# A change to a kernel

A Trainium2 kernel in raw Bass. Each change is traced through the code before it is run; then its result is given, and at the end why.

## The inputs

From the reference program:

~~~python
kernel_name = 'mk_gnn_preln_d1_gnn_r8_0395eb'
_drawn_inputs = setup_inputs
def setup_inputs(seed: int=0):
    np.random.seed(seed)
    _w = jnp.asarray
    def _rec_inputs():
        import jax
        import jax.numpy as jnp
        _gk = jax.random.key(seed)
        x = -0.000202 + 1 * jax.random.normal(jax.random.fold_in(_gk, 1), (12500, 64), jnp.float32)
        src = jax.random.randint(jax.random.fold_in(_gk, 2), (400000,), 0, 12500, jnp.int32)
        dst = jax.random.randint(jax.random.fold_in(_gk, 3), (400000,), 0, 12500, jnp.int32)
        _o = jnp.argsort(dst, stable=True)
        src = src[_o]
        dst = dst[_o]
        edge_attr_64 = -5.16925e-05 + 1.00005 * jax.random.normal(jax.random.fold_in(_gk, 12), (400000, 64), jnp.float32)
        return (x, src, dst, edge_attr_64)
    x, src, dst, edge_attr_64 = _rec_inputs()
    def _L0_gnn_setup():
        import jax, jax.numpy as jnp
        import numpy as np
        N_NODES = 12500
        N_EDGES = 200000
        N_GRAPHS = 256
        NODE = 64
        EDGE = 64
        GLOB = 64
        HID = 64
        def _lin_init(key, fan_in, fan_out):
            kw, kb = jax.random.split(key)
            bound = 1.0 / np.sqrt(fan_in)
            W = jax.random.uniform(kw, (fan_in, fan_out), minval=-bound, maxval=bound, dtype=jnp.float32)
            b = jax.random.uniform(kb, (fan_out,), minval=-bound, maxval=bound, dtype=jnp.float32)
            return (W, b)
        key = jax.random.key(seed)
        ks = jax.random.split(key, 9)
        x = jax.random.normal(ks[0], (N_NODES, NODE), dtype=jnp.float32)
        edge_index = jax.random.randint(ks[1], (2, N_EDGES), 0, N_NODES, dtype=jnp.int32)
        edge_attr = jax.random.normal(ks[2], (N_EDGES, EDGE), dtype=jnp.float32)
        u = jax.random.normal(ks[3], (N_GRAPHS, GLOB), dtype=jnp.float32)
        batch = jnp.sort(jax.random.randint(ks[4], (N_NODES,), 0, N_GRAPHS, dtype=jnp.int32))
        W1a, b1a = _lin_init(ks[5], NODE + EDGE, HID)
        W1b, b1b = _lin_init(ks[6], HID, HID)
        W2a, b2a = _lin_init(ks[7], NODE + HID + GLOB, HID)
        W2b, b2b = _lin_init(ks[8], HID, NODE)
        return {'x': x, 'edge_index': edge_index, 'edge_attr': edge_attr, 'u': u, 'batch': batch, 'W1a': W1a, 'b1a': b1a, 'W1b': W1b, 'b1b': b1b, 'W2a': W2a, 'b2a': b2a, 'W2b': W2b, 'b2b': b2b}
    _L0_gnn_all = _L0_gnn_setup()
    _L0_gnn_in = {k: v for k, v in _L0_gnn_all.items() if k in ('u', 'W1a', 'b1a', 'W1b', 'b1b', 'W2a', 'b2a', 'W2b', 'b2b')}
    del _L0_gnn_all
    return {'x': x, 'src': src, 'dst': dst, 'edge_attr_64': edge_attr_64, 'L0_gnn_u': _L0_gnn_in['u'], 'L0_gnn_W1a': _L0_gnn_in['W1a'], 'L0_gnn_b1a': _L0_gnn_in['b1a'], 'L0_gnn_W1b': _L0_gnn_in['W1b'], 'L0_gnn_b1b': _L0_gnn_in['b1b'], 'L0_gnn_W2a': _L0_gnn_in['W2a'], 'L0_gnn_b2a': _L0_gnn_in['b2a'], 'L0_gnn_W2b': _L0_gnn_in['W2b'], 'L0_gnn_b2b': _L0_gnn_in['b2b']}
def setup_inputs(seed=0):
    import zlib
    import numpy as np
    out = dict(_drawn_inputs(seed))
    spreads = {}
    factors = {'edge_attr_64': 5.505, 'L0_gnn_b1a': 8.0, 'L0_gnn_b1b': 4.402}
    for name, (base, spread) in spreads.items():
        noise = np.random.default_rng([zlib.crc32(name.encode()), seed]).standard_normal(out[name].shape)
        drawn = base * np.exp(spread * noise) if base else spread * noise
        out[name] = jnp.asarray(drawn.astype(out[name].dtype))
    for name, factor in factors.items():
        out[name] = (out[name] * factor).astype(out[name].dtype)
    return out
~~~

## The kernel

This version passes the check below. Parts that the changes do not touch are left out, as marked.

~~~python
from contextlib import ExitStack
import numpy as np
import concourse.bass as bass
from concourse import mybir
from concourse.alu_op_type import AluOpType as ALU
F32 = mybir.dt.float32
I32 = mybir.dt.int32
ACT = mybir.ActivationFunctionType
AX = mybir.AxisListType
ALPHA = 1.6732632423543772
LAM = 1.0507009873554805
EPS = 1e-5
D = 64
NODES = 12500
NP, NT = 125, 100
SPLIT = 112
EDGES = 400000
TILE = 128
TILES = EDGES // TILE
GT = 5
CG = 5
CHUNK_TILES = GT * CG
CHUNKS = TILES // CHUNK_TILES
GROUPS = TILES // GT
CE = CHUNK_TILES * TILE
RAW = 2
RING = 2 * CG
WIN = 32
WIDE = 512
WIDES = -(-NODES // WIDE)
ACC_COLS = WIDES * WIDE
BANK = 512
LT = 20
LCHUNKS = NT // LT
QT = 4
M = NODES // CHUNKS
assert M * CHUNKS == NODES and M <= 128
def build(nc, x, src_t, dst_t, dst_first, edge_t, u0, W1a, b1a, W1bT, b1b, W2a, b2a, W2b, b2b, out):
    P_dram = nc.dram_tensor("message_table", (NODES, D), F32, kind="Internal").ap()
    h_dram = nc.dram_tensor("normed", (NODES, D), F32, kind="Internal").ap()
    with ExitStack() as ctx:
        def sb(name, shape, dt=F32):
            return ctx.enter_context(nc.sbuf_tensor(name, shape, dt))
        def sem(name):
            return ctx.enter_context(nc.semaphore(name))
# ... lines 46 to 48 left out
        P_st = sb("P_st", [NP, 2, LT, D])
        hT = sb("hT", [128, 2, QT // 2 * 128])
        stat = sb("stat", [128, 2, 4, LT])
        acc = sb("acc", [128, ACC_COLS])
        dstl = sb("dstl", [128, TILES])
        base_i = sb("base_i", [128, GROUPS], I32)
        due_i = sb("due_i", [128, GROUPS], I32)
        ea = [sb(f"ea{b}", [128, CE]) for b in range(2)]
        idx = [sb(f"idx{b}", [128, CHUNK_TILES], I32) for b in range(2)]
        G = sb("G", [128, RING, GT * D])
        Z = sb("Z", [128, 2, GT * D])
        E = sb("E", [128, 2, GT * D])
        S = sb("S", [128, CG, GT, D + 1])
        hot = sb("hot", [128, CG, GT, WIN])
        iota_i = sb("iota_i", [128, WIDE], I32)
        iota = sb("iota", [128, WIDE])
# ... lines 65 to 67 left out
        warm = sb("warm", [128, 1])
        zero = sb("zero", [128, 1])
        one = sb("one", [128, 1])
        inside = sb("inside", [128, 1])
        late = sb("late", [128, 1])
        flag = sb("flag", [1, 2], I32)
        flag_f = sb("flag_f", [1, 1])
        kv = sb("kv", [128, 1])
        W_pair = sb("W_pair", [128, 128])
        b1a_rows = sb("b1a_rows", [128, D])
        W_edge = sb("W_edge", [D, D])
        W_h = sb("W_h", [D + 1, D])
        W_mean = sb("W_mean", [D + 1, D + 1])
        W_out = sb("W_out", [D + 1, D])
        W2m = sb("W2m", [D, D])
        W2g = sb("W2g", [D, D])
        W2b_s = sb("W2b_s", [D, D])
        W1bT_s = sb("W1bT_s", [D, D])
        b1b_s = sb("b1b_s", [D, 1])
        L_mean = sb("L_mean", [D, D + 1])
        L_u0 = sb("L_u0", [D, D + 1])
        L_one = sb("L_one", [D, D + 1])
# ... lines 90 to 101 left out
        ps = ctx.enter_context(nc.psum_tensor("ps", [128, 8, BANK], F32))
        def z_ps(par):
            return ps[:, par, 0:GT * D]
        def agg_ps(par):
            return ps[0:D + 1, 2 + par, 0:WIN]
        u_ps = ps[0:D + 1, 7, 0:D]
        wm_ps = ps[0:D + 1, 7, D:2 * D]
        wo_ps = ps[0:D + 1, 7, 2 * D:3 * D]
        in_ps = ps[0:1, 6, 0:1]
        x_in = [sem(f"x_in{k}") for k in range(LCHUNKS)]
        w_first = sem("w_first")
        w_in = sem("w_in")
        dst_in = sem("dst_in")
        base_in = sem("base_in")
        iota_ok = sem("iota_ok")
        ident_ok = sem("ident_ok")
        clear_ok = sem("clear_ok")
        acc_clear = sem("acc_clear")
# ... lines 120 to 130 left out
        p_ps_ok = sem("p_ps_ok")
        p_copied = sem("p_copied")
        p_out = [sem(f"p_out{b}") for b in range(2)]
        h_out = sem("h_out")
        wprep_ok = sem("wprep_ok")
        small_ok = sem("small_ok")
# ... lines 137 to 155 left out
        slow_z = sem("slow_z")
# ... lines 157 to 163 left out
            def __init__(self, pre):
                self.hT_ps = sem(pre + "hT_ps")
                self.hT = sem(pre + "hT")
                self.tot = sem(pre + "tot")
                self.yz = sem(pre + "yz")
                self.y1 = sem(pre + "y1")
                self.er = sem(pre + "er")
                self.v = sem(pre + "v")
                self.vT_ps = sem(pre + "vT_ps")
                self.vT = sem(pre + "vT")
                self.o_ps = sem(pre + "o_ps")
                self.o = sem(pre + "o")
        nd = NodeSems("node_")
        ag = NodeSems("again_")
        node_step = sem("node_step")
        hx_in = [sem(f"hx_in{b}") for b in range(2)]
        o_out = [sem(f"o_out{b}") for b in range(2)]
        again_go = sem("again_go")
        again_hx = sem("again_hx")
        again_out = sem("again_out")
        x_v = x.rearrange("(p t) d -> p (t d)", t=NT)
        P_v = P_dram.rearrange("(p t) d -> p (t d)", t=NT)
        h_v = h_dram.rearrange("(p t) d -> p (t d)", t=NT)
        N_W = 10 * 16
        PARTS = ((0, SPLIT), (SPLIT, NP))
        ln_chunks = [(NP, x_sb[0:NP, k * LT * D:(k + 1) * LT * D].rearrange("p (t d) -> p t d", d=D), LT, False)
                     for k in range(LCHUNKS)]
        ln_chunks += [(128, raw[:, t:min(t + LT, RAW * CHUNK_TILES), :], min(LT, RAW * CHUNK_TILES - t), True)
                      for t in range(0, RAW * CHUNK_TILES, LT)]
        units, first_unit = [], []
        for k, (_, _, n, _) in enumerate(ln_chunks):
            first_unit.append(len(units))
            units += [(k, t, min(QT, n - t)) for t in range(0, n, QT)]
        first_unit.append(len(units))
        TABLE_UNITS = first_unit[LCHUNKS]
        def load_x(eng, chunks):
            for k in chunks:
                for a, b in PARTS:
                    eng.dma_start(x_sb[a:b, k * LT * D:(k + 1) * LT * D], x_v[a:b, k * LT * D:(k + 1) * LT * D]
                                  ).then_inc(x_in[k], 16)
        block = ctx.enter_context(nc.Block())
        @block.sync
        def _(sp):
            def load_idx(c, par):
                sp.dma_start(idx[par][:, :], src_t[:, bass.ds(c * CHUNK_TILES, CHUNK_TILES)]).then_inc(idx_in[par], 16)
            def load_edges(c, par):
                sp.dma_start(ea[par][0:D, :], edge_t[bass.ds(c, 1), :, :].rearrange("c d e -> (c d) e")
                             ).then_inc(ea_in[par], 16)
            def load_nodes(m, par, signal):
                for j, t in enumerate((h_dram, x)):
                    sp.dma_start(hx[:, par, j, :], t[bass.ds(m * M, M), :]).then_inc(signal, 16)
            for c in range(RAW):
                load_idx(c, c)
            load_x(sp, range(2, LCHUNKS))
            sp.wait_ge(clear_ok, 1)
            for dst_ap, src_ap in ((W_pair[0:D, 0:D], W1a[0:D, :]), (W_pair[D:2 * D, D:2 * D], W1a[0:D, :]),
                                   (b1a_rows[:, :], b1a.broadcast_to((128, D)))):
                sp.dma_start(dst_ap, src_ap).then_inc(w_first, 16)
            for dst_ap, src_ap in (
                (W_h[0:D, :], W2a[0:D, :]), (W_h[D:D + 1, :], b2a),
                (L_u0[:, D:D + 1], u0), (W2g[:, :], W2a[2 * D:3 * D, :]), (W_edge[:, :], W1a[D:2 * D, :]),
                (W2m[:, :], W2a[D:2 * D, :]), (W1bT_s[:, :], W1bT), (b1b_s[:, :], b1b), (W2b_s[:, :], W2b),
                (W_out[D:D + 1, :], b2b),
            ):
                sp.dma_start(dst_ap, src_ap).then_inc(w_in, 16)
            sp.dma_start(base_i[:, :], dst_first.broadcast_to((128, GROUPS))).then_inc(base_in, 16)
            sp.dma_start(dstl[:, :].bitcast(I32), dst_t).then_inc(dst_in, 16)
            load_edges(0, 0)
            load_edges(1, 1)
            for k in range(LCHUNKS):
                cols = slice(k * LT * D, (k + 1) * LT * D)
                sp.wait_ge(h_ok, k + 1)
                for a, b in PARTS:
                    sp.dma_start(h_v[a:b, cols], x_sb[a:b, cols]).then_inc(h_out, 16)
                sp.wait_ge(p_copied, first_unit[k + 1])
                for a, b in PARTS:
                    sp.dma_start(P_v[a:b, cols], P_st[a:b, k % 2, :, :].rearrange("p t d -> p (t d)")
                                 ).then_inc(p_out[k % 2], 16)
            def step(c, par, n, waits=True, next_idx=True):
                if next_idx:
                    if waits:
                        sp.wait_ge(g_in[(1 - par) * CG + CG - 1], n * (16 * GT))
                    load_idx(c + 1, 1 - par)
                sp.wait_ge(z_ok, (c - 1) * CG)
                load_edges(c, par)
                if waits:
                    sp.wait_ge(nd.o, c - 3)
                load_nodes(c - 2, par, hx_in[par])
            sp.wait_ge(raw_in[0], 16 * CHUNK_TILES)
            load_idx(2, 0)
            sp.wait_ge(raw_in[1], 16 * CHUNK_TILES)
            load_idx(3, 1)
            sp.wait_ge(h_out, LCHUNKS * 32)
            step(2, 0, 0, waits=False, next_idx=False)
            sp.wait_ge(g_in[CG - 1], 16 * GT)
            load_idx(4, 0)
            step(3, 1, 0, waits=False, next_idx=False)
# ... lines 261 to 284 left out
        def _(pool):
            def gather(dst_rows, table, par, tile, signal):
                pool.indirect_dma_start(dst_rows, None, table,
                                        bass.IndirectOffsetOnAxis(idx[par][:, tile:tile + 1], 0)).then_inc(signal, 16)
            nc.gpsimd.memset(ident[:, :], 0.0).then_inc(ident_ok, 1)
            pool.wait_ge(ident_ok, 1)
            nc.gpsimd.affine_select(out=ident[:, :], in_=ident[:, :], compare_op=ALU.not_equal, fill=1.0, base=0,
                                    pattern=[[-1, 128]], channel_multiplier=1).then_inc(ident_ok, 1)
            for c in range(RAW):
                pool.wait_ge(idx_in[c], 16)
                for t in range(CHUNK_TILES):
                    gather(raw[:, c * CHUNK_TILES + t, :], x, c, t, raw_in[c])
            nc.gpsimd.iota(iota_i[:, :], [[1, WIDE]], base=0, channel_multiplier=0).then_inc(iota_ok, 1)
            nc.gpsimd.iota(due_i[:, :], [[M, CHUNKS], [0, CG]], base=-M, channel_multiplier=0).then_inc(iota_ok, 1)
            pool.wait_ge(p_out[0], 32 * ((LCHUNKS + 1) // 2))
            pool.wait_ge(p_out[1], 32 * (LCHUNKS // 2))
            def gather_chunk(c, par, loads, first=False):
                pool.wait_ge(idx_in[par], loads * 16)
                pool.sem_inc(slot_taken, 1)
                for q in range(CG):
                    if not first:
                        pool.wait_ge(zg_ok, c * CG + (q + 1 - RING))
                        pool.sem_inc(slot_taken, 1)
                    s = par * CG + q
                    for t in range(GT):
                        gather(G[:, s, t * D:(t + 1) * D], P_dram, par, q * GT + t, g_in[s])
            gather_chunk(2, 0, 2, first=True)
            gather_chunk(3, 1, 2, first=True)
            with pool.Fori(0, (CHUNKS - 5) // 2) as i:
                gather_chunk(i * 2 + 4, 0, i + 3)
                gather_chunk(i * 2 + 5, 1, i + 3)
            gather_chunk(CHUNKS - 1, 0, (CHUNKS + 1) // 2)
            pool.wait_ge(flag_ok, 1)
            with pool.If(pool.value_load(flag[0:1, 0:1], min_val=0, max_val=2 * EDGES) != 0):
                with pool.Fori(0, TILES) as t:
                    pool.wait_ge(slow_tile, t + 1)
                    pool.wait_ge(slow_idx, (t + 1) * 16)
                    pool.sem_inc(slow_step, 1)
                    gather(G[:, 0, 0:D], P_dram, 0, 0, slow_g)
        @block.scalar
        def _(act):
# ... lines 326 to 328 left out
            load_x(act, range(0, 2))
            act.wait_ge(clear_ok, 1)
            nc.scalar.activation(warm[:, :], eps[:, :], ACT.Sqrt)
            def square(k):
                rows, tiles, n, _ = ln_chunks[k]
                act.wait_ge(xc_ok, k + 1)
                if k >= 2:
                    act.wait_ge(var_ok, k - 1)
                nc.scalar.activation(sq[0:rows, k % 2, 0:n, :], tiles, ACT.Square).then_inc(sq_ok, 1)
            def deviation(k):
                rows, _, n, _ = ln_chunks[k]
                act.wait_ge(var_ok, k + 1)
                nc.scalar.activation(stat[0:rows, k % 2, 2, 0:n], stat[0:rows, k % 2, 1, 0:n], ACT.Sqrt, bias=eps[0:rows, :],
                                     scale=1.0 / D).then_inc(std_ok, 1)
            def copy_hT(n):
                k, _, nt = units[n]
                act.wait_ge(hT_ps_ok, n + 1)
                if n >= 2:
                    act.wait_ge(p_ps_ok, n - 1)
                used = nt // 2 * ln_chunks[k][0]
                nc.scalar.copy(hT[:, n % 2, 0:used], ps[:, n % 2, 0:used]).then_inc(hT_ok, 1)
            square(0)
            deviation(0)
            part = ACC_COLS // LCHUNKS
            for k in range(len(ln_chunks)):
                for j, n in enumerate(range(first_unit[k], first_unit[k + 1])):
                    copy_hT(n)
                    if k + 1 < len(ln_chunks):
                        if j == 0:
                            square(k + 1)
                        if j == 2:
                            deviation(k + 1)
                if k < LCHUNKS:
                    nc.scalar.copy(acc[:, k * part:(k + 1) * part], zero[:, :].broadcast_to((128, part))
                                   ).then_inc(acc_clear, 1)
            def exp_relu(c, par, q, first=False):
                slot = (par + q) % 2
                act.wait_ge(zg_ok, c * CG + (q + 1))
                if not (first and q < 2):
                    act.wait_ge(s_ok, c * CG + (q - 1))
                nc.scalar.activation(E[:, slot, :], Z[:, slot, :], ACT.Exp, bias=ln_alpha[:, :])
                nc.scalar.activation(Z[:, slot, :], Z[:, slot, :], ACT.Relu).then_inc(er_ok, 1)
            def node_hT(m, w):
                act.wait_ge(w.hT_ps, m + 1)
                nc.scalar.copy(nhT[0:D, :], ps[0:D, 4, 0:M]).then_inc(w.hT, 1)
            def node_exp(m, w):
                act.wait_ge(w.y1, m + 1)
                nc.scalar.activation(y_exp[:, :], y[:, :], ACT.Exp, bias=ln_alpha[0:M, :])
                nc.scalar.activation(y[:, :], y[:, :], ACT.Relu).then_inc(w.er, 1)
            def node_vT(m, w):
                act.wait_ge(w.vT_ps, m + 1)
                nc.scalar.copy(nvT[0:D, :], ps[0:D, 6, 0:M]).then_inc(w.vT, 1)
            def node_store(m, par, w, signal):
                act.wait_ge(w.o, m + 1)
                act.dma_start(out[bass.ds(m * M, M), :], o_st[:, par, :]).then_inc(signal, 16)
            def chunk(c, par):
                m = c - 2
                exp_relu(c, par, 0)
                node_hT(m, nd)
                exp_relu(c, par, 1)
                exp_relu(c, par, 2)
                node_exp(m, nd)
                exp_relu(c, par, 3)
                node_vT(m, nd)
                exp_relu(c, par, 4)
                node_store(m, par, nd, o_out[par])
# ... lines 395 to 400 left out
            chunk(CHUNKS - 1, 0)
            act.wait_ge(flag_ok, 1)
            with act.If(act.value_load(flag[0:1, 0:1], min_val=0, max_val=2 * EDGES) != 0):
                with act.Fori(0, TILES) as t:
                    act.wait_ge(slow_zg, t + 1)
                    nc.scalar.activation(E[:, 0, 0:D], Z[:, 0, 0:D], ACT.Exp, bias=ln_alpha[:, :])
                    nc.scalar.activation(Z[:, 0, 0:D], Z[:, 0, 0:D], ACT.Relu).then_inc(slow_er, 1)
            def node_tile(m, par, w, signal):
                node_hT(m, w)
                node_exp(m, w)
                node_vT(m, w)
                node_store(m, par, w, signal)
            for m in (CHUNKS - 2, CHUNKS - 1):
                node_tile(m, m % 2, nd, o_out[m % 2])
            for b in range(2):
                act.wait_ge(o_out[b], 16 + 16 * ((CHUNKS + 1 - b) // 2))
            with act.If(act.value_load(flag[0:1, 1:2], min_val=0, max_val=2 * EDGES) != 0):
                with act.Fori(0, CHUNKS) as m:
                    node_tile(m, 0, ag, again_out)
                act.wait_ge(again_out, 16 + 16 * CHUNKS)
        @block.vector
        def _(dve):
            HALF = (CHUNKS - 3) // 4
            steps = {dve_self: 0, slow_self: 0}
            def link(ins, s=dve_self):
                steps[s] += 1
                ins.then_inc(s, 1)
                dve.wait_ge(s, steps[s])
            def over_tiles(col, rows, n):
                return col.rearrange("p (t o) -> p t o", o=1).broadcast_to((rows, n, D))
            nc.vector.memset(W_pair[:, :], 0.0)
            nc.vector.memset(L_u0[:, :], 0.0)
            nc.vector.memset(L_one[:, :], 0.0)
            nc.vector.memset(W_mean[:, :], 0.0)
            nc.vector.memset(ln_alpha[:, :], float(np.log(ALPHA)))
            nc.vector.memset(eps[:, :], EPS)
            nc.vector.memset(zero[:, :], 0.0)
            nc.vector.memset(one[:, :], 1.0)
            nc.vector.memset(nhT[D:D + 1, :], 1.0)
            nc.vector.memset(nvT[D:D + 1, :], 1.0)
            link(nc.vector.memset(S[:, :, :, D:D + 1], 1.0))
            nc.vector.memset(L_one[:, D:D + 1], 1.0)
            nc.vector.memset(W_mean[D:D + 1, D:D + 1], 1.0).then_inc(clear_ok, 1)
            def centre(k):
                rows, h, n, gathered = ln_chunks[k]
                if gathered:
                    for c in range(RAW):
                        dve.wait_ge(raw_in[c], 16 * CHUNK_TILES)
                else:
                    dve.wait_ge(x_in[k], 32)
                st = stat[0:rows, k % 2, :, 0:n]
                link(nc.vector.tensor_reduce(out=st[:, 0, :], in_=h, op=ALU.add, axis=AX.X))
                link(nc.vector.tensor_scalar(st[:, 3, :], st[:, 0, :], -1.0 / D, None, ALU.mult))
                nc.vector.tensor_tensor(h, h, over_tiles(st[:, 3, :], rows, n), ALU.add).then_inc(xc_ok, 1)
            def variance(k):
                rows, _, n, _ = ln_chunks[k]
                dve.wait_ge(sq_ok, k + 1)
                nc.vector.tensor_reduce(out=stat[0:rows, k % 2, 1, 0:n], in_=sq[0:rows, k % 2, 0:n, :], op=ALU.add,
                                        axis=AX.X).then_inc(var_ok, 1)
            def normalise(k):
                rows, h, n, _ = ln_chunks[k]
                st = stat[0:rows, k % 2, :, 0:n]
                dve.wait_ge(std_ok, k + 1)
                link(nc.vector.reciprocal(st[:, 3, :], st[:, 2, :]))
                nc.vector.scalar_tensor_tensor(out=h, in0=h, scalar=0.0, in1=over_tiles(st[:, 3, :], rows, n),
                                               op0=ALU.max, op1=ALU.mult).then_inc(h_ok, 1)
            def copy_p(n):
                k, t0, nt = units[n]
                rows, tiles, _, gathered = ln_chunks[k]
                to = tiles if gathered else P_st[:, k % 2, :, :]
                if not gathered and k >= 2 and t0 == 0:
                    dve.wait_ge(p_out[k % 2], 32 * (k // 2))
                dve.wait_ge(p_ps_ok, n + 1)
                nc.vector.tensor_tensor(
                    to[:, t0:t0 + nt, :], ps[0:rows, 2 + n % 2, 0:nt * D].rearrange("p (t d) -> p t d", d=D),
                    b1a_rows[0:rows, :].rearrange("p (o d) -> p o d", o=1).broadcast_to((rows, nt, D)), ALU.add
                ).then_inc(p_copied, 1)
            def prepare_weights():
                link(nc.vector.tensor_reduce(out=rs[:, 0:1], in_=W1bT_s[:, :], op=ALU.add, axis=AX.X))
                nc.vector.scalar_tensor_tensor(out=L_mean[:, D:D + 1], in0=rs[:, 0:1], scalar=-ALPHA * LAM,
                                               in1=b1b_s[:, :], op0=ALU.mult, op1=ALU.add)
                nc.vector.tensor_scalar(L_mean[:, 0:D], W1bT_s[:, :], LAM, None, ALU.mult)
                nc.vector.tensor_scalar(W_out[0:D, :], W2b_s[:, :], LAM, None, ALU.mult).then_inc(wprep_ok, 1)
                dve.wait_ge(small_ok, 3)
                nc.vector.tensor_copy(W_mean[:, 0:D], wm_ps)
                nc.vector.scalar_tensor_tensor(out=W_out[D:D + 1, :], in0=wo_ps[D:D + 1, :], scalar=-ALPHA * LAM,
                                               in1=W_out[D:D + 1, :], op0=ALU.mult, op1=ALU.add)
                nc.vector.tensor_tensor(W_h[D:D + 1, :], W_h[D:D + 1, :], u_ps[D:D + 1, :], ALU.add).then_inc(wprep_ok, 1)
            centre(0)
            variance(0)
            normalise(0)
            dve.wait_ge(w_first, 48)
            for k in range(len(ln_chunks)):
                if k + 1 < len(ln_chunks):
                    centre(k + 1)
                for j, n in enumerate(range(first_unit[k], first_unit[k + 1])):
                    if k + 1 < len(ln_chunks):
                        if j == 2:
                            variance(k + 1)
                        if j == 4:
                            normalise(k + 1)
                    copy_p(n)
                if k == LCHUNKS - 1:
                    dve.wait_ge(w_in, N_W)
                    prepare_weights()
                    dve.wait_ge(base_in, 16)
                    dve.wait_ge(dst_in, 16)
                    nc.vector.tensor_tensor(
                        dstl[:, :].rearrange("p (g t) -> p g t", t=GT),
                        dstl[:, :].bitcast(I32).rearrange("p (g t) -> p g t", t=GT),
                        base_i[:, :].rearrange("p (g o) -> p g o", o=1).broadcast_to((128, GROUPS, GT)), ALU.subtract)
                    dve.wait_ge(iota_ok, 2)
                    link(nc.vector.tensor_copy(iota[:, :], iota_i[:, :]))
            dve.wait_ge(acc_clear, LCHUNKS)
            def add_window(g, par):
                base = dve.value_load(base_i[0:1, bass.ds(g, 1)], min_val=0, max_val=NODES - 1)
                dve.wait_ge(agg_ok, g + 1)
                window = acc[0:D + 1, bass.ds(base, WIN)]
                nc.vector.tensor_tensor(window, window, agg_ps(par), ALU.add).then_inc(acc_ok, 1)
            def combine(c, par, q, first=False):
                rows = raw[:, c * CHUNK_TILES + q * GT:c * CHUNK_TILES + (q + 1) * GT, :].rearrange("p t d -> p (t d)") \
                    if isinstance(c, int) and c < RAW else G[:, par * CG + q, :]
                slot = (par + q) % 2
                if not first:
                    dve.wait_ge(agg_ok, c * CG + (q + 1 - CG))
                nc.vector.tensor_tensor(
                    hot[:, q, :, :], iota[:, 0:WIN].rearrange("p (o w) -> p o w", o=1).broadcast_to((128, GT, WIN)),
                    dstl[:, bass.ds(c * CHUNK_TILES + q * GT, GT)].rearrange("p (t o) -> p t o", o=1).broadcast_to(
                        (128, GT, WIN)), ALU.is_equal).then_inc(hot_ok, 1)
                if not (isinstance(c, int) and c < RAW):
                    dve.wait_ge(g_in[par * CG + q], gathers(c, par) * (16 * GT))
                dve.wait_ge(z_ok, c * CG + (q + 1))
                nc.vector.tensor_tensor(Z[:, slot, :], rows, z_ps(slot), ALU.add).then_inc(zg_ok, 1)
                dve.wait_ge(er_ok, c * CG + (q + 1))
                nc.vector.scalar_tensor_tensor(
                    out=S[:, q, :, 0:D], in0=E[:, slot, :].rearrange("p (t d) -> p t d", d=D), scalar=ALPHA,
                    in1=Z[:, slot, :].rearrange("p (t d) -> p t d", d=D), op0=ALU.min, op1=ALU.add).then_inc(s_ok, 1)
                if not (first and q == 0):
                    if not (first and q == 1):
# ... lines 540 to 542 left out
            def gathers(c, par):
                return (CHUNKS - 1) // 2 if isinstance(c, int) else turn[0] + 1
            def node_totals(m, w):
                nc.vector.tensor_copy(tot[:, :], acc[0:D + 1, bass.ds(m * M, M)]).then_inc(w.tot, 1)
            def node_first(m, w, own):
                dve.wait_ge(w.yz, m + 1)
                nc.vector.tensor_scalar(rc[:, 0:1], ps[0:M, 5, 2 * D:2 * D + 1], 1.0, None, ALU.max).then_inc(own, 1)
                dve.wait_ge(own, m * 3 + 1)
                nc.vector.reciprocal(rc[:, 1:2], rc[:, 0:1]).then_inc(own, 1)
                dve.wait_ge(own, m * 3 + 2)
                nc.vector.tensor_scalar(y[:, :], ps[0:M, 5, D:2 * D], rc[:, 1:2], None, ALU.mult).then_inc(own, 1)
                dve.wait_ge(own, m * 3 + 3)
                nc.vector.tensor_tensor(y[:, :], y[:, :], ps[0:M, 5, 0:D], ALU.add).then_inc(w.y1, 1)
            def node_s(m, w):
                dve.wait_ge(w.er, m + 1)
                nc.vector.scalar_tensor_tensor(out=y[:, :], in0=y_exp[:, :], scalar=ALPHA, in1=y[:, :],
                                               op0=ALU.min, op1=ALU.add).then_inc(w.v, 1)
            def node_out(m, par, w, out_sem, stores):
                dve.wait_ge(out_sem, (stores + 1) * 16)
                dve.wait_ge(w.o_ps, m + 1)
                nc.vector.tensor_tensor(o_st[:, par, :], ps[0:M, 7, 0:D], hx[:, par, 1, :], ALU.add).then_inc(w.o, 1)
            def chunk(c, par, stores):
                m = c - 2
# ... lines 566 to 579 left out
            def loop(a, b):
                with dve.Fori(a, b) as i:
                    turn[0] = i
                    chunk(i * 2 + 2, 0, i)
                    chunk(i * 2 + 3, 1, i)
# ... lines 585 to 598 left out
            add_window(GROUPS - 1, (GROUPS - 1) % 2)
            dve.wait_ge(acc_ok, GROUPS)
            with dve.If(dve.value_load(flag[0:1, 0:1], min_val=0, max_val=2 * EDGES) != 0):
                base_b = base_i[:, :].rearrange("p (g o) -> p g o", o=1).broadcast_to((128, GROUPS, GT))
                as_groups = lambda a: a.rearrange("p (g t) -> p g t", t=GT)
                link(nc.vector.tensor_tensor(as_groups(dstl[:, :]), as_groups(dstl[:, :]), base_b, ALU.add), slow_self)
                nc.vector.scalar_tensor_tensor(out=dstl[:, :], in0=in_mask, scalar=-2.0 * ACC_COLS, in1=dstl[:, :],
                                               op0=ALU.mult, op1=ALU.add).then_inc(slow_tile, 1)
                dve.wait_ge(slow_tile, 1)
                nc.vector.tensor_copy(kv[:, :], dstl[:, 0:1]).then_inc(slow_acc, 1)
                with dve.Fori(0, TILES) as t:
                    dve.wait_ge(slow_g, (t + 1) * 16)
                    dve.wait_ge(slow_z, t + 1)
                    nc.vector.tensor_tensor(Z[:, 0, 0:D], G[:, 0, 0:D], ps[:, 0, 0:D], ALU.add).then_inc(slow_zg, 1)
                    dve.wait_ge(slow_er, t + 1)
                    nc.vector.scalar_tensor_tensor(out=S[:, 0, 0, 0:D], in0=E[:, 0, 0:D], scalar=ALPHA, in1=Z[:, 0, 0:D],
                                                   op0=ALU.min, op1=ALU.add).then_inc(slow_s, 1)
                    dve.wait_ge(slow_acc, t * WIDES + 1)
                    nc.vector.tensor_copy(kv[:, :], dstl[:, bass.ds(t, 1)]).then_inc(slow_s, 1)
                    dve.wait_ge(slow_s, (t + 1) * 2)
                    dve.sem_inc(slow_step, 1)
                    with dve.Fori(0, WIDES) as v:
                        n = t * WIDES + v
                        dve.wait_ge(slow_acc, n + 1)
                        nc.vector.tensor_scalar(hot_wide, iota[:, :], kv[:, 0:1], None, ALU.is_equal).then_inc(slow_hot, 1)
                        dve.wait_ge(slow_agg, n + 1)
                        nc.vector.tensor_scalar(kv[:, :], kv[:, :], -float(WIDE), None, ALU.add)
                        wide = acc[0:D + 1, bass.ds(v * WIDE, WIDE)]
                        nc.vector.tensor_tensor(wide, wide, ps[0:D + 1, 2, :], ALU.add).then_inc(slow_acc, 1)
                    dve.wait_ge(slow_acc, t * WIDES + (WIDES + 1))
                    dve.sem_inc(slow_tile, 1)
# ... lines 630 to 642 left out
                    node_s(m, ag)
                    dve.wait_ge(again_hx, (m + 1) * 32)
                    node_out(m, 0, ag, again_out, m)
                    dve.wait_ge(ag.o, m + 1)
                    dve.sem_inc(again_go, 1)
        @block.tensor
        def _(pe):
            mm = nc.tensor.matmul
            pe.wait_ge(ident_ok, 2)
            pe.wait_ge(w_first, 48)
            def products(n):
                k, _, nt = units[n]
                rows = ln_chunks[k][0]
                pe.wait_ge(hT_ok, n + 1)
                if n >= 2:
                    pe.wait_ge(p_copied, n - 1)
                for p in range(nt // 2):
                    last = mm(ps[0:rows, 2 + n % 2, p * 2 * D:(p + 1) * 2 * D], hT[:, n % 2, p * rows:(p + 1) * rows],
                              W_pair[:, :], start=True, stop=True)
                last.then_inc(p_ps_ok, 1)
            for n, (k, t0, nt) in enumerate(units):
                rows, tiles, _, _ = ln_chunks[k]
                pe.wait_ge(h_ok, k + 1)
                if n >= 2:
                    pe.wait_ge(hT_ok, n - 1)
                for p in range(nt // 2):
                    pair = tiles[:, t0 + 2 * p:t0 + 2 * p + 2, :].rearrange("p t d -> p (t d)")
                    last = nc.tensor.transpose(ps[:, n % 2, p * rows:(p + 1) * rows], pair, ident[0:rows, 0:rows])
                last.then_inc(hT_ps_ok, 1)
                if n >= 1:
                    products(n - 1)
                if n == TABLE_UNITS:
                    pe.wait_ge(wprep_ok, 1)
                    mm(u_ps, L_u0[:, :], W2g[:, :], start=True, stop=True).then_inc(small_ok, 1)
                    mm(wm_ps, L_mean[:, :], W2m[:, :], start=True, stop=True).then_inc(small_ok, 1)
                    mm(wo_ps, L_one[:, :], W2b_s[:, :], start=True, stop=True).then_inc(small_ok, 1)
            products(len(units) - 1)
            pe.wait_ge(wprep_ok, 2)
            pe.wait_ge(p_copied, len(units))
            def sum_group(c, par, q, first=False):
                pq = (q - 1) % CG
                pe.wait_ge(s_ok, c * CG + q)
                pe.wait_ge(hot_ok, c * CG + q)
                if not (first and q < 3):
                    pe.wait_ge(acc_ok, c * CG + (q - 2))
                for t in range(GT):
                    last = mm(agg_ps((par + q + 1) % 2), S[:, pq, t, :], hot[:, pq, t, :], start=(t == 0), stop=(t == GT - 1))
                last.then_inc(agg_ok, 1)
            def edge_group(c, par, loads, q, first=False):
                slot = (par + q) % 2
                if q == 0:
                    pe.wait_ge(ea_in[par], loads * 16)
                if not (first and q < 2):
                    pe.wait_ge(zg_ok, c * CG + (q - 1))
                for t in range(GT):
                    e0 = (q * GT + t) * TILE
                    last = mm(z_ps(slot)[:, t * D:(t + 1) * D], ea[par][0:D, e0:e0 + TILE], W_edge[:, :],
                              start=True, stop=True)
                last.then_inc(z_ok, 1)
                if not (first and q == 0):
                    sum_group(c, par, q, first)
            def node_hT(m, par, w, hx_sem, loads):
                pe.wait_ge(hx_sem, loads * 32)
                pe.sem_inc(node_step, 1)
                nc.tensor.transpose(ps[0:D, 4, 0:M], hx[:, par, 0, :], ident[0:M, 0:M]).then_inc(w.hT_ps, 1)
            def node_first(m, w):
                pe.wait_ge(w.hT, m + 1)
                pe.wait_ge(w.tot, m + 1)
                mm(ps[0:M, 5, 0:D], nhT[:, :], W_h[:, :], start=True, stop=True)
                mm(ps[0:M, 5, D:2 * D + 1], tot[:, :], W_mean[:, :], start=True, stop=True).then_inc(w.yz, 1)
            def node_vT(m, w):
                pe.wait_ge(w.v, m + 1)
                pe.sem_inc(node_step, 1)
                nc.tensor.transpose(ps[0:D, 6, 0:M], y[:, :], ident[0:M, 0:M]).then_inc(w.vT_ps, 1)
            def node_out(m, w):
                pe.wait_ge(w.vT, m + 1)
                mm(ps[0:M, 7, 0:D], nvT[:, :], W_out[:, :], start=True, stop=True).then_inc(w.o_ps, 1)
            def chunk(c, par, loads):
                m = c - 2
                edge_group(c, par, loads, 0)
                node_hT(m, par, nd, hx_in[par], loads - 1)
                edge_group(c, par, loads, 1)
                node_first(m, nd)
                edge_group(c, par, loads, 2)
                edge_group(c, par, loads, 3)
                node_vT(m, nd)
                edge_group(c, par, loads, 4)
                node_out(m, nd)
# ... lines 731 to 735 left out
                chunk(i * 2 + 3, 1, i + 2)
            pe.wait_ge(mask_ok, 1)
            mm(in_ps, inside[:, :], one[:, :], start=True, stop=True).then_inc(small_ok, 1)
            chunk(CHUNKS - 1, 0, (CHUNKS + 1) // 2)
            sum_group(CHUNKS, CHUNKS % 2, 0)
            pe.wait_ge(flag_ok, 1)
            with pe.If(pe.value_load(flag[0:1, 0:1], min_val=0, max_val=2 * EDGES) != 0):
                with pe.Fori(0, TILES) as t:
                    pe.wait_ge(slow_ea, (t + 1) * 16)
                    mm(ps[:, 0, 0:D], ea[0][0:D, 0:TILE], W_edge[:, :], start=True, stop=True).then_inc(slow_z, 1)
                    pe.wait_ge(slow_s, (t + 1) * 2)
                    pe.sem_inc(slow_step, 1)
                    with pe.Fori(0, WIDES) as v:
                        pe.wait_ge(slow_hot, t * WIDES + v + 1)
                        mm(ps[0:D + 1, 2, :], S[:, 0, 0, :], hot_wide, start=True, stop=True).then_inc(slow_agg, 1)
            def node_tile(m, par, w, hx_sem, loads):
                node_hT(m, par, w, hx_sem, loads)
                node_first(m, w)
                node_vT(m, w)
                node_out(m, w)
# ... lines 756 to 760 left out
def kernel(x, src, dst, edge_attr_64, L0_gnn_u, L0_gnn_W1a, L0_gnn_b1a, L0_gnn_W1b, L0_gnn_b1b, L0_gnn_W2a, L0_gnn_b2a,
# ... lines 762 to 782 left out
    args = [nc.dram_tensor(name, v.shape, mybir.dt.from_np(v.dtype), kind="ExternalInput").ap() for name, v in arrays.items()]
    out = nc.dram_tensor("out", (NODES, D), F32, kind="ExternalOutput").ap()
# ... lines 785 to 788 left out
~~~

## The check

Each version is built for the chip and then run in the instruction-level simulator with its race detector on. The run must end, and the outputs must be finite and agree with the reference within bounds. A version can fail by a data race, a semaphore race, a deadlock, NaN or inf, wrong values, a read of memory that it has not written, or a refusal by the build. The simulator fills memory that was never written with NaN and refuses most reads of bytes that still belong to an earlier tile.

## Change 1, to the kernel above

~~~diff
--- before.py
+++ after.py
@@ -74,8 +74,7 @@
         flag_f = sb("flag_f", [1, 1])
         kv = sb("kv", [128, 1])
         W_pair = sb("W_pair", [128, 128])
-        b1a_rows = sb("b1a_rows", [128, D])
-        W_edge = sb("W_edge", [D, D])
+        W_edge = sb("W_edge", [D + 1, D])
         W_h = sb("W_h", [D + 1, D])
         W_mean = sb("W_mean", [D + 1, D + 1])
         W_out = sb("W_out", [D + 1, D])
@@ -184,7 +183,7 @@
         x_v = x.rearrange("(p t) d -> p (t d)", t=NT)
         P_v = P_dram.rearrange("(p t) d -> p (t d)", t=NT)
         h_v = h_dram.rearrange("(p t) d -> p (t d)", t=NT)
-        N_W = 10 * 16
+        N_W = 11 * 16
         PARTS = ((0, SPLIT), (SPLIT, NP))
         ln_chunks = [(NP, x_sb[0:NP, k * LT * D:(k + 1) * LT * D].rearrange("p (t d) -> p t d", d=D), LT, False)
                      for k in range(LCHUNKS)]
@@ -216,12 +215,11 @@
                 load_idx(c, c)
             load_x(sp, range(2, LCHUNKS))
             sp.wait_ge(clear_ok, 1)
-            for dst_ap, src_ap in ((W_pair[0:D, 0:D], W1a[0:D, :]), (W_pair[D:2 * D, D:2 * D], W1a[0:D, :]),
-                                   (b1a_rows[:, :], b1a.broadcast_to((128, D)))):
-                sp.dma_start(dst_ap, src_ap).then_inc(w_first, 16)
+            for j in range(2):
+                sp.dma_start(W_pair[j * D:(j + 1) * D, j * D:(j + 1) * D], W1a[0:D, :]).then_inc(w_first, 16)
             for dst_ap, src_ap in (
                 (W_h[0:D, :], W2a[0:D, :]), (W_h[D:D + 1, :], b2a),
-                (L_u0[:, D:D + 1], u0), (W2g[:, :], W2a[2 * D:3 * D, :]), (W_edge[:, :], W1a[D:2 * D, :]),
+                (L_u0[:, D:D + 1], u0), (W2g[:, :], W2a[2 * D:3 * D, :]), (W_edge[0:D, :], W1a[D:2 * D, :]), (W_edge[D:D + 1, :], b1a),
                 (W2m[:, :], W2a[D:2 * D, :]), (W1bT_s[:, :], W1bT), (b1b_s[:, :], b1b), (W2b_s[:, :], W2b),
                 (W_out[D:D + 1, :], b2b),
             ):
@@ -347,20 +345,38 @@
                     act.wait_ge(p_ps_ok, n - 1)
                 used = nt // 2 * ln_chunks[k][0]
                 nc.scalar.copy(hT[:, n % 2, 0:used], ps[:, n % 2, 0:used]).then_inc(hT_ok, 1)
+            def copy_p(n):
+                k, t0, nt = units[n]
+                rows, tiles, _, gathered = ln_chunks[k]
+                to = tiles if gathered else P_st[:, k % 2, :, :]
+                if not gathered and k >= 2 and t0 == 0:
+                    act.wait_ge(p_out[k % 2], 32 * (k // 2))
+                act.wait_ge(p_ps_ok, n + 1)
+                nc.scalar.copy(to[:, t0:t0 + nt, :], ps[0:rows, 2 + n % 2, 0:nt * D].rearrange("p (t d) -> p t d", d=D)
+                               ).then_inc(p_copied, 1)
             square(0)
             deviation(0)
-            part = ACC_COLS // LCHUNKS
+            square(1)
+            parts = 2 * (len(ln_chunks) - LCHUNKS)
+            part = ACC_COLS // parts
+            cleared = 0
             for k in range(len(ln_chunks)):
                 for j, n in enumerate(range(first_unit[k], first_unit[k + 1])):
                     copy_hT(n)
-                    if k + 1 < len(ln_chunks):
-                        if j == 0:
-                            square(k + 1)
-                        if j == 2:
-                            deviation(k + 1)
-                if k < LCHUNKS:
-                    nc.scalar.copy(acc[:, k * part:(k + 1) * part], zero[:, :].broadcast_to((128, part))
-                                   ).then_inc(acc_clear, 1)
+                    if n >= 1 and n != TABLE_UNITS:
+                        copy_p(n - 1)
+                    if j == 0 and k + 1 < len(ln_chunks):
+                        deviation(k + 1)
+                    if j == 2 and k + 2 < len(ln_chunks):
+                        square(k + 2)
+                    if k >= LCHUNKS and j < 2:
+                        end = ACC_COLS if cleared == parts - 1 else (cleared + 1) * part
+                        nc.scalar.copy(acc[:, cleared * part:end], zero[:, :].broadcast_to((128, end - cleared * part))
+                                       ).then_inc(acc_clear, 1)
+                        cleared += 1
+                if k == LCHUNKS - 1:
+                    copy_p(first_unit[k + 1] - 1)
+            copy_p(len(units) - 1)
             def exp_relu(c, par, q, first=False):
                 slot = (par + q) % 2
                 act.wait_ge(zg_ok, c * CG + (q + 1))
@@ -438,13 +454,16 @@
             nc.vector.memset(one[:, :], 1.0)
             nc.vector.memset(nhT[D:D + 1, :], 1.0)
             nc.vector.memset(nvT[D:D + 1, :], 1.0)
+            for b in range(2):
+                nc.vector.memset(ea[b][D:D + 1, :], 1.0)
             link(nc.vector.memset(S[:, :, :, D:D + 1], 1.0))
             nc.vector.memset(L_one[:, D:D + 1], 1.0)
             nc.vector.memset(W_mean[D:D + 1, D:D + 1], 1.0).then_inc(clear_ok, 1)
             def centre(k):
                 rows, h, n, gathered = ln_chunks[k]
                 if gathered:
-                    for c in range(RAW):
+                    last = (k - LCHUNKS) * LT + n - 1
+                    for c in range(last // CHUNK_TILES + 1):
                         dve.wait_ge(raw_in[c], 16 * CHUNK_TILES)
                 else:
                     dve.wait_ge(x_in[k], 32)
@@ -464,17 +483,6 @@
                 link(nc.vector.reciprocal(st[:, 3, :], st[:, 2, :]))
                 nc.vector.scalar_tensor_tensor(out=h, in0=h, scalar=0.0, in1=over_tiles(st[:, 3, :], rows, n),
                                                op0=ALU.max, op1=ALU.mult).then_inc(h_ok, 1)
-            def copy_p(n):
-                k, t0, nt = units[n]
-                rows, tiles, _, gathered = ln_chunks[k]
-                to = tiles if gathered else P_st[:, k % 2, :, :]
-                if not gathered and k >= 2 and t0 == 0:
-                    dve.wait_ge(p_out[k % 2], 32 * (k // 2))
-                dve.wait_ge(p_ps_ok, n + 1)
-                nc.vector.tensor_tensor(
-                    to[:, t0:t0 + nt, :], ps[0:rows, 2 + n % 2, 0:nt * D].rearrange("p (t d) -> p t d", d=D),
-                    b1a_rows[0:rows, :].rearrange("p (o d) -> p o d", o=1).broadcast_to((rows, nt, D)), ALU.add
-                ).then_inc(p_copied, 1)
             def prepare_weights():
                 link(nc.vector.tensor_reduce(out=rs[:, 0:1], in_=W1bT_s[:, :], op=ALU.add, axis=AX.X))
                 nc.vector.scalar_tensor_tensor(out=L_mean[:, D:D + 1], in0=rs[:, 0:1], scalar=-ALPHA * LAM,
@@ -486,32 +494,27 @@
                 nc.vector.scalar_tensor_tensor(out=W_out[D:D + 1, :], in0=wo_ps[D:D + 1, :], scalar=-ALPHA * LAM,
                                                in1=W_out[D:D + 1, :], op0=ALU.mult, op1=ALU.add)
                 nc.vector.tensor_tensor(W_h[D:D + 1, :], W_h[D:D + 1, :], u_ps[D:D + 1, :], ALU.add).then_inc(wprep_ok, 1)
+            last = len(ln_chunks) - 1
             centre(0)
+            centre(1)
             variance(0)
             normalise(0)
-            dve.wait_ge(w_first, 48)
-            for k in range(len(ln_chunks)):
-                if k + 1 < len(ln_chunks):
+            for k in range(1, last + 1):
+                variance(k)
+                if k < last:
                     centre(k + 1)
-                for j, n in enumerate(range(first_unit[k], first_unit[k + 1])):
-                    if k + 1 < len(ln_chunks):
-                        if j == 2:
-                            variance(k + 1)
-                        if j == 4:
-                            normalise(k + 1)
-                    copy_p(n)
-                if k == LCHUNKS - 1:
-                    dve.wait_ge(w_in, N_W)
-                    prepare_weights()
-                    dve.wait_ge(base_in, 16)
-                    dve.wait_ge(dst_in, 16)
-                    nc.vector.tensor_tensor(
-                        dstl[:, :].rearrange("p (g t) -> p g t", t=GT),
-                        dstl[:, :].bitcast(I32).rearrange("p (g t) -> p g t", t=GT),
-                        base_i[:, :].rearrange("p (g o) -> p g o", o=1).broadcast_to((128, GROUPS, GT)), ALU.subtract)
-                    dve.wait_ge(iota_ok, 2)
-                    link(nc.vector.tensor_copy(iota[:, :], iota_i[:, :]))
-            dve.wait_ge(acc_clear, LCHUNKS)
+                normalise(k)
+            dve.wait_ge(w_in, N_W)
+            prepare_weights()
+            dve.wait_ge(base_in, 16)
+            dve.wait_ge(dst_in, 16)
+            nc.vector.tensor_tensor(
+                dstl[:, :].rearrange("p (g t) -> p g t", t=GT),
+                dstl[:, :].bitcast(I32).rearrange("p (g t) -> p g t", t=GT),
+                base_i[:, :].rearrange("p (g o) -> p g o", o=1).broadcast_to((128, GROUPS, GT)), ALU.subtract)
+            dve.wait_ge(iota_ok, 2)
+            link(nc.vector.tensor_copy(iota[:, :], iota_i[:, :]))
+            dve.wait_ge(acc_clear, 2 * (len(ln_chunks) - LCHUNKS))
             def add_window(g, par):
                 base = dve.value_load(base_i[0:1, bass.ds(g, 1)], min_val=0, max_val=NODES - 1)
                 dve.wait_ge(agg_ok, g + 1)
@@ -649,7 +652,7 @@
         def _(pe):
             mm = nc.tensor.matmul
             pe.wait_ge(ident_ok, 2)
-            pe.wait_ge(w_first, 48)
+            pe.wait_ge(w_first, 32)
             def products(n):
                 k, _, nt = units[n]
                 rows = ln_chunks[k][0]
@@ -669,14 +672,15 @@
                     pair = tiles[:, t0 + 2 * p:t0 + 2 * p + 2, :].rearrange("p t d -> p (t d)")
                     last = nc.tensor.transpose(ps[:, n % 2, p * rows:(p + 1) * rows], pair, ident[0:rows, 0:rows])
                 last.then_inc(hT_ps_ok, 1)
-                if n >= 1:
+                if n >= 1 and n != TABLE_UNITS:
                     products(n - 1)
-                if n == TABLE_UNITS:
-                    pe.wait_ge(wprep_ok, 1)
-                    mm(u_ps, L_u0[:, :], W2g[:, :], start=True, stop=True).then_inc(small_ok, 1)
-                    mm(wm_ps, L_mean[:, :], W2m[:, :], start=True, stop=True).then_inc(small_ok, 1)
-                    mm(wo_ps, L_one[:, :], W2b_s[:, :], start=True, stop=True).then_inc(small_ok, 1)
+                if n == TABLE_UNITS - 1:
+                    products(n)
             products(len(units) - 1)
+            pe.wait_ge(wprep_ok, 1)
+            mm(u_ps, L_u0[:, :], W2g[:, :], start=True, stop=True).then_inc(small_ok, 1)
+            mm(wm_ps, L_mean[:, :], W2m[:, :], start=True, stop=True).then_inc(small_ok, 1)
+            mm(wo_ps, L_one[:, :], W2b_s[:, :], start=True, stop=True).then_inc(small_ok, 1)
             pe.wait_ge(wprep_ok, 2)
             pe.wait_ge(p_copied, len(units))
             def sum_group(c, par, q, first=False):
@@ -696,7 +700,7 @@
                     pe.wait_ge(zg_ok, c * CG + (q - 1))
                 for t in range(GT):
                     e0 = (q * GT + t) * TILE
-                    last = mm(z_ps(slot)[:, t * D:(t + 1) * D], ea[par][0:D, e0:e0 + TILE], W_edge[:, :],
+                    last = mm(z_ps(slot)[:, t * D:(t + 1) * D], ea[par][0:D + 1, e0:e0 + TILE], W_edge[:, :],
                               start=True, stop=True)
                 last.then_inc(z_ok, 1)
                 if not (first and q == 0):
@@ -742,7 +746,7 @@
             with pe.If(pe.value_load(flag[0:1, 0:1], min_val=0, max_val=2 * EDGES) != 0):
                 with pe.Fori(0, TILES) as t:
                     pe.wait_ge(slow_ea, (t + 1) * 16)
-                    mm(ps[:, 0, 0:D], ea[0][0:D, 0:TILE], W_edge[:, :], start=True, stop=True).then_inc(slow_z, 1)
+                    mm(ps[:, 0, 0:D], ea[0][0:D + 1, 0:TILE], W_edge[:, :], start=True, stop=True).then_inc(slow_z, 1)
                     pe.wait_ge(slow_s, (t + 1) * 2)
                     pe.sem_inc(slow_step, 1)
                     with pe.Fori(0, WIDES) as v:
~~~

### Trace

1. The hunks, in order.
- `b1a_rows` goes and `W_edge` grows to 65 rows.
- `N_W` goes from 160 to 176.
- `w_first` loads go from three to two. The `w_in` list gains `(W_edge[D:D + 1, :], b1a)`.
- ACT gets `copy_p`, a prologue `square(1)`, a new order for `deviation`/`square`, and `acc` clearing in six parts at k >= 5.
- DVE memsets `ea[b][D:D + 1, :]`. `centre` waits on fewer `raw_in` semaphores.
- DVE loses `copy_p` and the `w_first` wait. Its loop becomes variance/centre/normalise, and the weight work moves after it.
- PE waits `w_first` 32, moves `products(24)` earlier, and runs the three small matmuls after all units.
- The edge matmuls, slow path included, contract over 65 rows.

2. Arithmetic: `ln_chunks` has 5 + 3 = 8 entries of n = 20 ×7 and 10. `first_unit` = [0,5,10,15,20,25,30,35,38], so `TABLE_UNITS` = 25. Unit 37 has nt = 2.

3. DMA counts. `w_first` gets 2×16 = 32, and PE waits 32. The `w_in` list is W_h, its b2a row, L_u0, W2g, W_edge, its b1a row, W2m, W1bT_s, b1b_s, W2b_s, W_out row: 11, or 176. The source `b1a` was broadcast to (128, D); `b2a` already goes bare into a one-row slice. The reshaping in `kernel` is left out, so the shape of `b1a` rests on its printed use as a row.

4. Who writes row 64 of both matmul operands? `ea[b][64]` is memset on DVE before the instruction carrying `clear_ok`. SP waits `clear_ok` before `load_edges`, which writes only `0:D`, and PE waits `ea_in`. The b1a row is covered by `w_in` 176 → DVE → `wprep_ok` → `pe.wait_ge(wprep_ok, 2)`. Start partition 64 is a quadrant start. K = 65 on both operands agrees, and the output stays [128, 64].

5. Is the bias counted once? P_st and raw now hold the product without b1a. Each edge gets it from the row of ones, in the raw chunks, gathered chunks and slow path alike. The value of Z is unchanged up to fp32 rounding.

6. LayerNorm handshake, first trips. ACT: square(0), deviation(0), square(1). DVE: centre(0), centre(1), variance(0) (`sq_ok` 1), normalise(0) (`std_ok` 1), variance(1) (`sq_ok` 2), centre(2), normalise(1) (`std_ok` 2). At n = 0 ACT does copy_hT(0), which needs `h_ok` 1, then deviation(1) with `var_ok` 2. Variance(1) needs only square(1), already issued. At j = 2 square(2) needs `xc_ok` 3 and `var_ok` 1; both come. Middle, k = 3: deviation(4) needs variance(4), whose square(4) was issued at k = 2. square(5) needs centre(5), which waits `raw_in[0]` = 400; Pool gathers without waiting for either engine. Last: square(7) at k = 5, deviation(7) at k = 6, then none. No cycle.

7. Buffer reuse in `stat` and `sq`. Does centre(k+1) overwrite parity (k-1)%2 too soon? normalise(k-1) precedes it on DVE, and centre(k+1)'s own `tensor_reduce` is linked before its `tensor_scalar` writes slot 3, which covers that normalise's reads. deviation(k) writes slot 2 after `var_ok` k+1, and variance(k) follows normalise(k-1), hence normalise(k-2). square(k) waits `var_ok` k-1, so sq[k%2] has been reduced. normalise(k) reads h written by centre(k) through xc_ok → sq_ok → var_ok → std_ok. Closed.

8. Partial `raw_in` wait. k = 5: last = 19, 19//25+1 = 1, tiles 0..19 all from gather chunk 0. k = 6: last = 39 gives 2. k = 7: 49 gives 2. Chunk 1 gathers write tiles 25..49, disjoint from 0..19.

9. ACT against PE over units. At n ACT does copy_hT(n) (`hT_ps_ok` n+1, `p_ps_ok` n-1), then copy_p(n-1) (`p_ps_ok` n). PE does transpose(n) (`hT_ok` n-1), then products(n-1) (`hT_ok` n, `p_copied` n-2). For n = 10, products(9) needs copy_p(7), done at n = 8. Closed for ordinary units.

10. The seam at 24/25. PE at n = 24: transposes, products(23), products(24) needing `hT_ok` 25 and `p_copied` 23. ACT has copy_hT(24) in that trip and copy_p(22) at n = 23. ACT then does copy_p(23), and copy_p(24) on `p_ps_ok` 25. At n = 25 both sides skip unit 24. n = 26 resumes with unit 25. The final products(37) and copy_p(37) give `p_copied` = 38. Each unit is handled once.

11. PSUM banks. ACT reads bank 2 + (n-1)%2 in copy_p while PE may write products(n) in the other bank. products(n+1) waits `p_copied` n. Transposes return to bank n%2 only after `hT_ok` n-1. No bank is shared at once.

12. `P_st` reuse. copy_p(10) waits `p_out[0]` >= 32, from SP's chunk 0 stores after `p_copied` 5 (copy_p(4) at n = 5). copy_p(15) needs `p_out[1]` 32 and copy_p(20) needs `p_out[0]` 64. SP has passed those k values without needing a later ACT step.

13. In-place raw writes now come from ACT. copy_p(n) follows `p_ps_ok` n+1. PE's transposes of the same tiles precede those products; the Trainium skill's TensorE page states that matmuls complete in program order. Does DVE's first combine still see these rows, now that ACT writes them? It waits `z_ok`, and PE starts edges only after `p_copied` 38. Ordered. The same wait protects banks 2 and 3 before the aggregation matmuls.

14. Removed DVE `w_first` wait: it covered `b1a_rows`, which no printed code now reads. PE has its own wait for W_pair.

15. Weights at the end. DVE sets `wprep_ok` 1 after normalise(7). PE reaches it after products(37), issues three matmuls in bank 7, and waits 2. DVE waits `small_ok` 3. ACT meanwhile needs only PE units. The later `small_ok` increment remains the fourth.

16. `acc` clearing. parts = 6, part = 12800//6 = 2133. The sixth part covers 10665..12800, width 2135. k = 5, 6, 7 each have j = 0 and 1, so `acc_clear` reaches 6 = the DVE wait. `zero` is covered by `clear_ok`. The clears precede the wait before any window add.

17. Legality: ACT copies from PSUM to SBUF in fp32 with shapes (rows, nt, 64) on both sides. Space does not grow: 256 bytes of `b1a_rows` go. `in_mask` and `hot_wide` are defined in left-out lines; no printed line writes row 64 of `ea` under that name after the memset.

18. Forecast: no fault was found. The riskiest new access is DVE's read of raw rows written by ACT, closed by `pe.wait_ge(p_copied, len(units))` ahead of `z_ok`. Next is row 64 of `ea`, closed by `clear_ok`. The remaining risk lies in left-out aliases and the shape of `b1a`. A pass is expected.

Verdict before the run: it passes the check (chance of passing: 88 in 100).

### Result

The version passed the check.

## Why change 1 passed

A near version deadlocked:

~~~text
DeadlockException: Deadlock detected!
simulate(): machine quiescent with 27 timeline(s) still parked — deadlock:
  core 0 I-1111: parked on SemWait { wait: SyncWait { sync_type: semaphore, id: 122, ant_name: Some("hT_ps_ok"), wait_mode: sem_ge_imm, wait_value: Some(27), wait_reg: None }, receive_overhead_ns: 4 }
  core 0 I-114: parked on SemWait { wait: SyncWait { sync_type: semaphore, id: 150, ant_name: Some("z_ok"), wait_mode: sem_ge_imm, wait_value: Some(5), wait_reg: None }, receive_overhead_ns: 0 }
[cut]
~~~

From that version to this one:

~~~diff
--- before.py
+++ after.py
@@ -677,10 +677,9 @@
                 if n == TABLE_UNITS - 1:
                     products(n)
-                if n == TABLE_UNITS:
-                    pe.wait_ge(wprep_ok, 1)
-                    mm(u_ps, L_u0[:, :], W2g[:, :], start=True, stop=True).then_inc(small_ok, 1)
-                    mm(wm_ps, L_mean[:, :], W2m[:, :], start=True, stop=True).then_inc(small_ok, 1)
-                    mm(wo_ps, L_one[:, :], W2b_s[:, :], start=True, stop=True).then_inc(small_ok, 1)
             products(len(units) - 1)
+            pe.wait_ge(wprep_ok, 1)
+            mm(u_ps, L_u0[:, :], W2g[:, :], start=True, stop=True).then_inc(small_ok, 1)
+            mm(wm_ps, L_mean[:, :], W2m[:, :], start=True, stop=True).then_inc(small_ok, 1)
+            mm(wo_ps, L_one[:, :], W2b_s[:, :], start=True, stop=True).then_inc(small_ok, 1)
             pe.wait_ge(wprep_ok, 2)
             pe.wait_ge(p_copied, len(units))
~~~

The easiest place to break was PE's wait for `wprep_ok`. `prepare_weights()` now follows the whole DVE loop, so its first increment comes only after `normalise(7)`. This version reaches `pe.wait_ge(wprep_ok, 1)` after `products(len(units) - 1)`. By then PE has passed `h_ok` 8, which `normalise(7)` increments, so DVE can reach `prepare_weights()` without further PE work.

The near version kept the wait under `if n == TABLE_UNITS`, with n = 25. PE had then signalled `hT_ps_ok` 26 times. ACT passed `copy_hT(25)` and parked in `copy_hT(26)`, on the message's `hT_ps_ok` >= 27. `square(7)` comes later, after `copy_hT(27)`. DVE's `variance(7)` therefore lacks `sq_ok` 8 and never reaches `wprep_ok`. That closes the cycle PE, DVE, ACT, PE. The DVE and PE waits are read from the code, since the printed message is cut. The other parked wait, `z_ok` >= 5, matches SP's `step(2, ...)`: no edge group had run.

The deciding rule comes from the code: an engine's stream must not wait for a result whose chain needs a later instruction of that same stream. The passing kernel before the change held the same wait at n = 25 safely, because DVE called `prepare_weights()` at `k == LCHUNKS - 1`, after `copy_p(24)`, ahead of the later chunks' copies.

On a chip. No chip run of this version is shown, and a pass in the simulator leaves that open.

The trace in hindsight. The forecast was right. Step 15 decided it: DVE increments `wprep_ok` after `normalise(7)`, and "PE reaches it after products(37)". Step 6 supplies the rest, with `square(7)` at k = 5 and `deviation(7)` at k = 6. Step 18 ranked the raw rows and row 64 of `ea` as the riskiest accesses, while the near version shows that the placement of the `wprep_ok` wait was the tight one. The result settles step 3's doubt about the shape of `b1a`, which rested on left-out lines of `kernel`, and the build's acceptance of the 65-row operands. Whether the slow path ran is not shown, so the pass is no evidence for its 65-row matmul, and the left-out slow loads into `ea` stay unread.

To carry over. When weight preparation or similar work is moved later on one engine, follow every wait on its semaphore in the other engines, and check that the producer's chain needs nothing the waiting engine issues after that wait.
